# Rebalancing PSUM evacuation between ScalarE and VectorE, and reordering the final-tile projection, expert and output work

A Trainium2 kernel in raw Bass, reviewed for correctness before it was run.

## The reference

~~~python
import numpy as np
import jax
import jax.numpy as jnp
def _softmax(x, axis=-1):
    return jax.nn.softmax(x, axis=axis)
def _gelu(x):
    return jax.nn.gelu(x, approximate=True)
def _silu(x):
    return jax.nn.silu(x)
def _sigmoid(x):
    return jax.nn.sigmoid(x)
def _layernorm(x, axis=-1, eps=1e-05):
    m = jnp.mean(x, axis=axis, keepdims=True)
    v = jnp.var(x, axis=axis, keepdims=True)
    return (x - m) / jnp.sqrt(v + eps)
def _scatter_add(tgt, idx, src, axis=0):
    return tgt.at[idx].add(src)
def _segment_sum(src, seg, n):
    return jax.ops.segment_sum(src, seg, n)
kernel_name = 'mk_adaln_d1_jaxref_r8_d32ec3'
def setup_inputs(seed: int=0):
    np.random.seed(seed)
    _w = jnp.asarray
    def _L0_attn_setup():
        import jax, jax.numpy as jnp
        import numpy as np
        DIM = 128
        NUM_HEADS = 16
        DIM_HEAD = 64
        INNER = NUM_HEADS * DIM_HEAD
        def rotate_half(t):
            x1, x2 = jnp.split(t, 2, axis=-1)
            return jnp.concatenate([-x2, x1], axis=-1)
        def rope_pos(n, d, dtype=jnp.float32):
            inv_freq = 1.0 / 10000.0 ** (jnp.arange(0, d, 2, dtype=jnp.float32) / d)
            freqs = jnp.arange(n, dtype=jnp.float32)[:, None] * inv_freq[None, :]
            return jnp.concatenate([freqs, freqs], axis=-1).astype(dtype)
        def apply_rope(pos, t):
            return t * jnp.cos(pos) + rotate_half(t) * jnp.sin(pos)
        key = jax.random.key(seed)
        k1, k2, k3, k4 = jax.random.split(key, 4)
        b, n = (2, 256)
        x = jax.random.normal(k1, (b, n, DIM), dtype=jnp.float32)
        s = DIM ** (-0.5)
        Wq = jax.random.normal(k2, (DIM, INNER), dtype=jnp.float32) * s
        Wkv = jax.random.normal(k3, (DIM, 2 * DIM_HEAD), dtype=jnp.float32) * s
        Wo = jax.random.normal(k4, (INNER, DIM), dtype=jnp.float32) * INNER ** (-0.5)
        return {'x': x, 'Wq': Wq, 'Wkv': Wkv, 'Wo': Wo}
    _L0_attn_in = _L0_attn_setup()
    def _L0_ffn_setup():
        import jax, jax.numpy as jnp
        import numpy as np
        TOP_K = 2
        N_EXPERTS = 8
        key = jax.random.key(seed)
        k1, k2, k3, k4 = jax.random.split(key, 4)
        B, C, L, O, E = (8, 512, 128, 128, N_EXPERTS)
        scale = 1.0 / np.sqrt(L)
        return {'x': jax.random.normal(k1, (B, C, L), dtype=jnp.float32), 'gate_w': jax.random.normal(k2, (E, L), dtype=jnp.float32) * scale, 'expert_w': jax.random.normal(k3, (E, O, L), dtype=jnp.float32) * scale, 'expert_b': jax.random.normal(k4, (E, O), dtype=jnp.float32) * scale}
    _L0_ffn_in = _L0_ffn_setup()
    _L0_c = _w((lambda *s: np.random.randn(*s).astype(np.float32) * 0.05)(2, 128))
    _L0_wmod = _w((lambda *s: np.random.randn(*s).astype(np.float32) * 0.05)(128, 6 * 128) * 128 ** (-0.5))
    _d = {'L0_attn_x': _L0_attn_in['x'], 'L0_attn_Wq': _L0_attn_in['Wq'], 'L0_attn_Wkv': _L0_attn_in['Wkv'], 'L0_attn_Wo': _L0_attn_in['Wo'], 'L0_ffn_gate_w': _L0_ffn_in['gate_w'], 'L0_ffn_expert_w': _L0_ffn_in['expert_w'], 'L0_ffn_expert_b': _L0_ffn_in['expert_b'], 'L0_c': _L0_c, 'L0_wmod': _L0_wmod}
    _x0 = _d['L0_attn_x']
    _d['L0_attn_x'] = jax.random.normal(jax.random.fold_in(jax.random.key(seed), 1), (2, 1024, 128), dtype=_x0.dtype)
    del _x0
    return _d
def reference(L0_attn_x, L0_attn_Wq, L0_attn_Wkv, L0_attn_Wo, L0_ffn_gate_w, L0_ffn_expert_w, L0_ffn_expert_b, L0_c, L0_wmod):
    def _L0_attn_ref(x, Wq, Wkv, Wo):
        import jax, jax.numpy as jnp
        import numpy as np
        DIM = 128
        NUM_HEADS = 16
        DIM_HEAD = 64
        INNER = NUM_HEADS * DIM_HEAD
        def rotate_half(t):
            x1, x2 = jnp.split(t, 2, axis=-1)
            return jnp.concatenate([-x2, x1], axis=-1)
        def rope_pos(n, d, dtype=jnp.float32):
            inv_freq = 1.0 / 10000.0 ** (jnp.arange(0, d, 2, dtype=jnp.float32) / d)
            freqs = jnp.arange(n, dtype=jnp.float32)[:, None] * inv_freq[None, :]
            return jnp.concatenate([freqs, freqs], axis=-1).astype(dtype)
        def apply_rope(pos, t):
            return t * jnp.cos(pos) + rotate_half(t) * jnp.sin(pos)
        b, n, _ = x.shape
        scale = DIM_HEAD ** (-0.5)
        q = x @ Wq
        kv = x @ Wkv
        k, v = jnp.split(kv, 2, axis=-1)
        q = q.reshape(b, n, NUM_HEADS, DIM_HEAD).transpose(0, 2, 1, 3)
        pos = rope_pos(n, DIM_HEAD, x.dtype)
        q = apply_rope(pos, q)
        k = apply_rope(pos, k)
        q = q * scale
        sim = jnp.einsum('bhid,bjd->bhij', q, k)
        causal = jnp.triu(jnp.ones((n, n), dtype=bool), k=1)
        neg = -jnp.finfo(sim.dtype).max
        sim = jnp.where(causal, neg, sim)
        sim = sim - jnp.max(sim, axis=-1, keepdims=True)
        attn = jax.nn.softmax(sim, axis=-1)
        out = jnp.einsum('bhij,bjd->bhid', attn, v)
        out = out.transpose(0, 2, 1, 3).reshape(b, n, INNER)
        return out @ Wo
    def _L0_ffn_ref(x, gate_w, expert_w, expert_b):
        import jax, jax.numpy as jnp
        import numpy as np
        TOP_K = 2
        N_EXPERTS = 8
        B, C, L = x.shape
        E, O, _ = expert_w.shape
        xt = x.reshape(-1, L)
        router_logits = jnp.einsum('tl,el->te', xt, gate_w)
        probs = jax.nn.softmax(router_logits.astype(jnp.float32), axis=-1)
        routing_weights, selected = jax.lax.top_k(probs, TOP_K)
        comb = jnp.sum(jax.nn.one_hot(selected, E, dtype=routing_weights.dtype) * routing_weights[..., None], axis=1)
        comb = comb.astype(x.dtype)
        out = jnp.zeros((xt.shape[0], O), dtype=x.dtype)
        for e in range(E):
            ye = xt @ expert_w[e].T + expert_b[e]
            out = out + ye * comb[:, e:e + 1]
        return out.reshape(B, C, O)
    x = L0_attn_x
    mod = (_silu(L0_c) @ L0_wmod).reshape(L0_c.shape[0], 6, 1, -1)
    sa, ca, ga, sb, cb, gb = (mod[:, 0], mod[:, 1], mod[:, 2], mod[:, 3], mod[:, 4], mod[:, 5])
    ga = (2 * (ga >= 0) - 1) * jnp.maximum(jnp.abs(ga), 0.25)
    gb = (2 * (gb >= 0) - 1) * jnp.maximum(jnp.abs(gb), 0.25)
    h = _layernorm(x, axis=-1) * (1 + ca) + sa
    x = x + ga * _L0_attn_ref(h, L0_attn_Wq, L0_attn_Wkv, L0_attn_Wo)
    h = _layernorm(x, axis=-1) * (1 + cb) + sb
    x = x + gb * _L0_ffn_ref(h, L0_ffn_gate_w, L0_ffn_expert_w, L0_ffn_expert_b)
    return x
_drawn_inputs = setup_inputs
def setup_inputs(seed=0):
    import zlib
    import numpy as np
    out = dict(_drawn_inputs(seed))
    spreads = {}
    factors = {'L0_ffn_expert_b': 6.066}
    for name, (base, spread) in spreads.items():
        noise = np.random.default_rng([zlib.crc32(name.encode()), seed]).standard_normal(out[name].shape)
        drawn = base * np.exp(spread * noise) if base else spread * noise
        out[name] = jnp.asarray(drawn.astype(out[name].dtype))
    for name, factor in factors.items():
        out[name] = (out[name] * factor).astype(out[name].dtype)
    return out
~~~

## The kernel before

This version passed the check below.

Parts that the change does not touch are left out, as marked.

~~~python
import numpy as np
import concourse.bass as bass
from concourse import mybir
from contextlib import ExitStack
B, N, DIM = 2, 1024, 128
HEADS, DH = 16, 64
HALF = DH // 2
EXPERTS, TOPK = 8, 2
T = 128
TILES = N // T
PAIRS = HEADS // 2
STEPS = PAIRS * B
TOTAL = TILES * STEPS
BANK = 512
SCALE = float(DH) ** -0.5
EPS = 1e-5
MASKED = 3.0e38
SA, CA, GA, SB, CB, GB = range(6)
LOOPS = ((2, 8), (10, 14))
def blocks(j):
    return j + 1
def uses(j):
    return 1 if blocks(j) <= 4 else 2
def stages(j, step):
    table = {
        0: [("kv", j + 1)],
        1: [("wo", j - 1), ("comb_T", j - 2)],
        9: [("norm2_T", j - 1), ("k_T", j + 1)],
        14: [("norm1_T", j + 2), ("router", j - 1)],
        15: [("bias", j - 2)],
    }
    if j == 0:
        table[0] = [("kv", 1), ("q_second", 0)]
    return [(name, t) for name, t in table.get(step, []) if 0 <= t < TILES]
HEAD = [("norm1_T", 0), ("kv", 0), ("q_first", 0), ("k_T", 0), ("norm1_T", 1)]
TAIL = [("comb_T", TILES - 2), ("bias", TILES - 2), ("norm2_T", TILES - 1), ("router", TILES - 1),
        ("comb_T", TILES - 1), ("bias", TILES - 1)]
FILLS = {"norm1_T": (0, 1), "kv": (0, 1), "q_first": (1, 1), "q_second": (1, 1), "k_T": (1, 0),
# ... lines 39 to 58 left out
AT_STEP, AT_STAGE = ledger()
RSTD = {(1, 0): 1, (1, 1): 2}
# ... lines 61 to 65 left out
RSTD[2, TILES - 1] = len(RSTD) + 1
def added(t, n):
    return n + (t * (STEPS + B) + B)
def summed_before(t, expert, b):
    return ((t - (TILES - 2)) * EXPERTS + expert) * B + b
def bank_counts(j, step):
    if isinstance(step, tuple):
        step, first = step
# ... lines 74 to 87 left out
def build(nc, x, wq, wkv, wo, gate, expert_w, expert_b, c_t, wmod,
          cos_q, sin_q, cos_k, sin_k, ident, mask, out):
    f32, f32r, bf16, u32 = mybir.dt.float32, mybir.dt.float32r, mybir.dt.bfloat16, mybir.dt.uint32
    ALU, ACT, AX = mybir.AluOpType, mybir.ActivationFunctionType, mybir.AxisListType
    ctx = ExitStack()
    with ctx:
        def sb(name, shape, dt=f32):
            return ctx.enter_context(nc.sbuf_tensor(name, shape, dt))
        def bank(name, shape):
            return ctx.enter_context(nc.psum_tensor(name, shape, f32))
        def sem(name):
            return ctx.enter_context(nc.semaphore(name))
# ... lines 100 to 148 left out
        P = [sb(f"P{i}", [T, N]) for i in range(2)]
        PT = [[sb(f"PT{i}{h}", [T, N]) for h in range(2)] for i in range(2)]
# ... lines 151 to 172 left out
        S = [bank(f"S{h}", [T, N]) for h in range(2)]
# ... lines 174 to 177 left out
        o_out, o_query, o_expert, o_recip = (o_ps[:, i * T:(i + 1) * T] for i in range(4))
        def last_bank(t, half, b):
            if t == TILES - 1:
                return S[b][:, half * BANK:(half + 1) * BANK]
# ... lines 182 to 212 left out
        least_ready = [sem("least_even"), sem("least_odd")]
        probs = [sem("probs_even"), sem("probs_odd")]
        o_full = sem("o_full")
        o_free = sem("o_free")
        recips_ready = sem("recips_ready")
        rows_ready = sem("rows_ready")
        cols_ready = sem("cols_ready")
        wo_last = sem("wo_last")
        attn_last = sem("attn_last")
        x1_last = sem("x1_last")
        products = sem("products")
        summed = sem("summed")
        out_last = sem("out_last")
        x1_ready = sem("x1_ready")
        sorted_ready = sem("sorted_ready")
        router_exp = sem("router_exp")
        comb_ready = sem("comb_ready")
        y_added = sem("y_added")
        y_ready = sem("y_ready")
        out_ready = sem("out_ready")
        stored = sem("stored")
        dve_link, pool_link = sem("dve_link"), sem("pool_link")
        block = ctx.enter_context(nc.Block())
        @block.sync
        def _(sp):
            x_v = x.rearrange("b (j p) d -> p b j d", p=T)
            for b in range(B):
                sp.dma_start(x_sb[:, b, 0:2, :], x_v[:, b, 0:2, :]).then_inc(loaded["x0"], 16)
            sp.dma_start(ident_sb[:], ident).then_inc(loaded["consts"], 16)
            sp.dma_start(wkv_sb[:], wkv).then_inc(loaded["w"], 16)
# ... lines 243 to 250 left out
            for b in range(B):
                sp.dma_start(x_sb[:, b, 2:TILES, :], x_v[:, b, 2:TILES, :]).then_inc(loaded["x1"], 16)
            sp.dma_start(wo_sb[:], wo.rearrange("(h p) d -> p h d", p=2 * DH)).then_inc(loaded["late"], 16)
            sp.dma_start(we_sb[:], expert_w).then_inc(loaded["late"], 16)
# ... lines 255 to 262 left out
            def store(t):
                for b in range(B):
                    if t == TILES - 1:
                        sp.wait_ge(out_last, b + 1)
                    else:
                        sp.wait_ge(out_ready, B * t + b + 1)
                    sp.dma_start(out[b, t * T:(t + 1) * T, :], (y_last if t == TILES - 1 else out_sb)[b][:]).then_inc(stored, 16)
            for j in range(TILES):
                if j >= 1:
# ... lines 272 to 276 left out
                if j >= 1:
                    sp.wait_ge(q_ready, (j - 1) * STEPS + PAIRS)
                with sp.Fori(1, PAIRS // 2) as hp:
                    for b in range(B):
# ... lines 281 to 294 left out
        def _(pe):
# ... lines 296 to 314 left out
                                     start=True, stop=False)
                    nc.tensor.matmul(S[h][:, at + c0:at + c1], qT[b][:, h, :], k_stack[:, 1, b, c0:c1],
                                     start=False, stop=(c1 < width))
                nc.tensor.matmul(S[h][:, at + width - T:at + width], ident_bf[:], mask_bf[:],
                                 start=False, stop=True).then_inc(scores[h], 1)
            def turn_probs(j, s, step, h):
                a, b = bank_counts(j, step)
                pe.wait_ge(probs[h], s + 1)
                nb = blocks(j)
                if uses(j) == 1:
                    chunks = [((bankA, bankB)[h], (fullA, fullB)[h], (freeA, freeB)[h], (a, b)[h], 0, nb)]
                else:
                    chunks = [(bankA, fullA, freeA, a + h, 0, 4), (bankB, fullB, freeB, b + h, 4, nb)]
                for bank_, full, free, count, k0, k1 in chunks:
                    fill(free, count)
                    for k in range(k0, k1):
                        last = nc.tensor.transpose(bank_[:, (k - k0) * T:(k - k0 + 1) * T],
                                                   P[h][:, k * T:(k + 1) * T], ident_sb[:])
                    last.then_inc(full, 1)
            def product_read(j, step):
                if isinstance(step, int) and step == 0:
                    if j >= 3:
                        pe.wait_ge(y_added, added(j - 3, STEPS))
                elif j >= 2:
                    pe.wait_ge(y_added, step + added(j - 2, 0))
            def side_work(j, s, step, hp, b, last_in_bank):
                if not (isinstance(s, int) and s < 1):
# ... lines 342 to 346 left out
                if j + 1 < TILES:
                    ins = nc.tensor.matmul(o_query, h1T[:, (j + 1) % 2, b, :], wq_sb[:, bass.ds(hp * 2 * DH, 2 * DH)],
                                           start=True, stop=True)
                    if last_in_bank:
                        ins.then_inc(o_full, 1)
                if j >= 2:
                    nc.tensor.matmul(o_expert, h2T[:, j % 2, b, :], we_sb[:, bass.ds(hp * DIM, DIM)],
                                     start=True, stop=True)
            def pv(j, s, step, b):
                pe.wait_ge(rows_ready, s + 1)
                nc.tensor.transpose(o_recip, recip_rows[b][:].rearrange("p h d -> p (h d)"), ident_sb[:])
                a_count, b_count = bank_counts(j, step)
                pe.wait_ge(freeA, a_count + uses(j))
                pe.wait_ge(freeB, b_count + uses(j))
                nb = blocks(j)
                for k in range(nb):
                    for h in range(2):
                        last = nc.tensor.matmul(o_out[h * DH:(h + 1) * DH, :], v_sb[:, b, k, :],
                                                PT[b][h][:, k * T:(k + 1) * T],
                                                start=(k == 0), stop=(k == nb - 1))
                last.then_inc(o_full, 1)
            def stage(name, t):
                a, b = AT_STAGE[name, t]
                if name == "norm1_T":
                    pe.wait_ge(normed1_ready, t + 1)
                    fill(freeB, b)
                    for i in range(B):
                        last = nc.tensor.transpose(bankB[:, i * T:(i + 1) * T], normed1[:, i, :], ident_sb[:])
                    last.then_inc(fullB, 1)
                elif name == "kv":
                    pe.wait_ge(freeB, AT_STAGE["norm1_T", t][1] + 1)
                    fill(freeB, b)
                    for i in range(B):
                        last = nc.tensor.matmul(bankB[:, i * 2 * DH:(i + 1) * 2 * DH], h1T[:, t % 2, i, :], wkv_sb[:],
                                                start=True, stop=True)
                    last.then_inc(fullB, 1)
                elif name in ("q_first", "q_second"):
                    c = int(name == "q_second")
# ... lines 385 to 437 left out
            def last_projection(b, first, end):
                pe.wait_ge(o_free, TOTAL - 2)
                for hp in range(first, end):
                    last = nc.tensor.matmul(S[b][:, 0:DIM], oT[(TILES - 1) % 2][:, b, hp, :], wo_sb[:, hp, :],
                                            start=(hp == 0), stop=(hp == PAIRS - 1))
                if end == PAIRS:
                    last.then_inc(wo_last, 1)
            def one_step(j, step, at, hp, b, prev, nxt):
                s = step + j * STEPS
                if not (isinstance(s, int) and s + 2 >= TOTAL):
# ... lines 448 to 458 left out
            for n, m in enumerate((SA, CA, SB, CB)):
                last = nc.tensor.matmul(bankA[:, n * B:(n + 1) * B], wmod_sb[:, m * DIM:(m + 1) * DIM],
                                        silu[:, 2, :], start=True, stop=True)
            last.then_inc(fullA, 1)
            pe.wait_ge(loaded["consts"], 16)
            pe.wait_ge(loaded["w"], 32)
# ... lines 465 to 475 left out
            ka, kb = AT_STAGE["k_T", 0]
            pe.wait_ge(freeA, ka + 1)
            pe.wait_ge(masks_ready, 1)
            qk(0, 0, 0, 0)
# ... lines 480 to 482 left out
            for j in range(TILES):
                for step in plan(j):
# ... lines 485 to 487 left out
                                at = hp * 2 + b
                                one_step(j, at, (at, step[0]), hp, b, (j, (at - 1, step[0])), j)
                        continue
                    prev = (j, step - 1) if step else ((j - 1, STEPS - 1) if j else None)
                    nxt = j if step < STEPS - 1 else (j + 1 if j + 1 < TILES else None)
                    if step == STEPS - 1 and nxt is not None:
                        pe.wait_ge(freeA, AT_STAGE["k_T", nxt][0] + 1)
                    one_step(j, step, step, step // 2, step % 2, prev, nxt)
                    if step == 0 and j == 1:
                        pe.wait_ge(loaded["late"], 64)
                    for name, t in stages(j, step):
                        stage(name, t)
            last_projection(1, 0, PAIRS - 1)
            pe.wait_ge(o_free, TOTAL - 1)
            last_projection(0, PAIRS - 1, PAIRS)
            pe.wait_ge(y_added, added(TILES - 3, STEPS))
            pv(TILES - 1, TOTAL - 1, STEPS - 1, 1)
            stage(*TAIL[0])
            pe.wait_ge(o_free, TOTAL)
            last_projection(1, PAIRS - 1, PAIRS)
            stage(*TAIL[1])
            for b in range(B):
                last_products(TILES - 2, 0, b)
            last_products(TILES - 2, 1, 0)
            stage(*TAIL[2])
            last_products(TILES - 2, 1, 1)
            stage(*TAIL[3])
            pe.wait_ge(attn_last, B)
            for half in range(2):
                for b in range(B):
                    last_products(TILES - 1, half, b)
            stage(*TAIL[4])
            stage(*TAIL[5])
        @block.scalar
        def _(act):
            act.dma_start(c_sb[:], c_t).then_inc(loaded["mod"], 16)
            act.dma_start(wmod_sb[:], wmod).then_inc(loaded["mod"], 16)
            def turn_queries(s, b):
                act.wait_ge(q_turned, s + 1)
                nc.scalar.copy(qT[b][:].rearrange("p h t -> p (h t)"), q_ps[:, 0:2 * T]).then_inc(qT_ready, 1)
            def keep_probs(j, s, at, b, h):
                a, _ = bank_counts(j, at)
                if uses(j) == 1 and h == 1:
                    return
                cols = min(blocks(j), 4) * T
                act.wait_ge(fullA, a + (h + 1))
                if not (isinstance(s, int) and s < 2):
                    act.wait_ge(o_full, s)
                nc.scalar.copy(PT[b][h][:, 0:cols], bankA[:, 0:cols]).then_inc(freeA, 1)
            def exponential(j, s, b, h, turned):
                act.wait_ge(least_ready[h], s + 1)
                if turned is not None:
                    act.wait_ge(*turned)
                width, at = blocks(j) * T, score_chunks(j)[0]
                nc.scalar.activation(P[h][:, 0:width], S[h][:, at:at + width], ACT.Exp,
                                     bias=least[:, h:h + 1], scale=-1.0,
                                     accum_out=sums[b][:, h:h + 1]).then_inc(probs[h], 1)
            def one_step(j, step, at, b, nxt):
                s = step + j * STEPS
                if not (isinstance(s, int) and s + 2 >= TOTAL):
                    turn_queries(s + 2, b)
                a, bb = bank_counts(j, at)
                for h in range(2):
                    keep_probs(j, s, at, b, h)
                    if nxt is not None:
# ... lines 553 to 556 left out
                        if not (isinstance(s, int) and s < 1):
                            act.wait_ge(recips_ready, s)
                        exponential(nxt, s + 1, 1 - b, h, turned)
            def stage(name, t):
                a, b = AT_STAGE[name, t]
                if name == "norm1_T":
                    act.wait_ge(fullB, b + 1)
                    if t == 0:
                        act.wait_ge(freeA, 1)
                    for i in range(B):
                        last = nc.scalar.activation(h1T[:, t % 2, i, :], bankB[:, i * T:(i + 1) * T], ACT.Identity,
                                                    bias=mod_cols[:, 0, i:i + 1], scale=mod_cols[:, 1, i:i + 1])
                    last.then_inc(freeB, 1)
                elif name == "norm2_T":
                    act.wait_ge(fullB, b + 1)
                    for i in range(B):
                        last = nc.scalar.activation(h2T[:, t % 2, i, :], bankB[:, i * T:(i + 1) * T], ACT.Identity,
                                                    bias=mod_cols[:, 2, i:i + 1], scale=mod_cols[:, 3, i:i + 1])
                    last.then_inc(freeB, 1)
                elif name == "q_first":
                    wide_highs(0)
                elif name == "router":
                    act.wait_ge(sorted_ready, t + 1)
                    for i in range(B):
                        last = nc.scalar.activation(e_sorted[:, i, :], sorted_l[:, i, :], ACT.Exp,
                                                    bias=neg_top[:, i:i + 1], accum_out=e_sum[:, i:i + 1])
                    last.then_inc(router_exp, 1)
                elif name == "k_T":
                    act.wait_ge(fullA, a + 1)
                    nc.scalar.copy(k_stack[:, :, :, t * T:(t + 1) * T],
                                   bankA[:].rearrange("p (s b t) -> p s b t", s=2, b=B)).then_inc(freeA, 1)
            def wide_highs(c):
                for i in range(B):
                    act.wait_ge(wide_sum, 2 * c + i + 1)
                    nc.scalar.copy(q_split[:, 0, i, 4 * c:4 * c + 4, :, 0, :].rearrange("p n h d -> p (n h) d"),
                                   wide_cos[:, i]).then_inc(wide_high, 1)
            act.wait_ge(halves_ready, 1)
            nc.scalar.activation(warm[:], minus_half[:], ACT.Exp)
            act.wait_ge(loaded["mod"], 32)
            nc.scalar.activation(silu[:, 0, :], c_sb[:], ACT.Exp, scale=-1.0).then_inc(silu_exp, 1)
            act.wait_ge(loaded["consts"], 16)
            nc.scalar.copy(ident_bf[:], ident_sb[:])
            nc.scalar.copy(ident_r[:], ident_sb[:])
            for name, t in HEAD[:-1]:
                stage(name, t)
                if name == "kv":
                    act.wait_ge(loaded["mask"], 16)
                    nc.scalar.copy(mask_bf[:], mask_sb[:]).then_inc(masks_ready, 1)
            turn_queries(0, 0)
            turn_queries(1, 1)
# ... lines 607 to 625 left out
        def _(dve):
            links = [0]
            def link(ins):
                links[0] += 1
                ins.then_inc(dve_link, 1)
                dve.wait_ge(dve_link, links[0])
            def smallest(j, s, h):
                dve.wait_ge(scores[h], s + 1)
                width, at = blocks(j) * T, score_chunks(j)[0]
                nc.vector.tensor_reduce(least[:, h:h + 1], S[h][:, at:at + width], AX.X, ALU.min)\
                    .then_inc(least_ready[h], 1)
            def keep_probs(j, s, at, b, h):
                _, bc = bank_counts(j, at)
                if uses(j) == 1 and h == 0:
                    return
                first = 0 if uses(j) == 1 else 4
                cols = (blocks(j) - first) * T
                dve.wait_ge(fullB, bc + 1 if uses(j) == 1 else bc + (h + 1))
                if not (isinstance(s, int) and s < 2):
                    dve.wait_ge(o_full, s)
                nc.vector.tensor_copy(PT[b][h][:, first * T:first * T + cols], bankB[:, 0:cols]).then_inc(freeB, 1)
            def reciprocals(j, s, b):
                dve.wait_ge(probs[1], s + 1)
                if not (isinstance(s, int) and s < 2):
                    dve.wait_ge(rows_ready, s - 1)
                nc.vector.reciprocal(recips[b][:], sums[b][:]).then_inc(recips_ready, 1)
                if j == 0:
                    dve.wait_ge(recips_ready, s + 1)
                    nc.vector.tensor_copy(recip_rows[b][:], recips[b][:].unsqueeze(2).to_broadcast([T, 2, DH]))\
                        .then_inc(rows_ready, 1)
            def expert(j, step, hp, b):
                dve.wait_ge(y_added, step + (added(j - 2, 0) - 1))
                nc.vector.scalar_tensor_tensor(out=y[b][:], in0=o_expert, scalar=comb[j % 2][:, b, bass.ds(hp, 1)],
                                               in1=y[b][:], op0=ALU.mult, op1=ALU.add).then_inc(y_added, 1)
                dve.wait_ge(y_added, step + added(j - 2, 0))
            def later(j):
                return uses(j) == 2
            def one_step(j, step, at, hp, b, nxt, prev, prev_hp, before):
                s = step + j * STEPS
                for h in range(2):
                    if nxt is not None:
                        smallest(nxt, s + 1, h)
                    keep_probs(j, s, at, b, h)
                    if h == 0 and before is not None:
                        expert(*before)
                reciprocals(j, s, b)
                outputs(j, step, s, hp, b, prev, prev_hp)
            def outputs(j, step, s, hp, b, prev, prev_hp):
                dve.wait_ge(o_full, s + 1)
                if prev is not None:
                    nc.vector.tensor_copy(recip_cols[:], o_recip).then_inc(cols_ready, 1)
# ... lines 677 to 681 left out
                if prev is not None:
                    dve.wait_ge(cols_ready, s)
                    nc.vector.tensor_tensor(oT[prev % 2][:, 1 - b].rearrange("p h t -> p (h t)")
                                            [:, bass.ds(prev_hp * T, T)],
                                            o_out, recip_cols[:], ALU.mult).then_inc(o_free, 1)
                if 2 <= j < TILES and not later(j) and not (isinstance(step, int) and step == 0):
                    expert(j, step, hp, b)
# ... lines 689 to 703 left out
            def norm1(t):
                if t < TILES:
                    dve.wait_ge(rstd_ready, RSTD[1, t])
                    if t >= 1:
                        dve.wait_ge(fullB, AT_STAGE["norm1_T", t - 1][1] + 1)
                    normalise(x_sb[:, :, t, :], normed1, mean_var, rstd, normed1_ready)
            def norm2_stats(t):
# ... lines 711 to 727 left out
            def stage(name, t):
                a, b = AT_STAGE[name, t]
                if name == "kv":
                    dve.wait_ge(fullB, b + 1)
                    kv = bankB[:, 0:B * 2 * DH].rearrange("p (b d) -> p b d", b=B)
                    nc.vector.tensor_copy(v_sb[:, :, t, :], kv[:, :, DH:2 * DH])
                    if t >= 1:
                        dve.wait_ge(k_ready, t)
                    for i in range(B):
                        last = rope(bankB[:, i * 2 * DH:i * 2 * DH + DH], k_cos[:, i:i + 1], k_sin[:, i:i + 1],
                                    cosk_sb[:, t, :], sink_sb[:, t, :], 1)
                    last.then_inc(freeB, 1)
                elif name in ("q_first", "q_second"):
                    c = int(name == "q_second")
# ... lines 742 to 750 left out
                elif name == "wo":
                    dve.wait_ge(fullA, a + 1)
                    nc.vector.tensor_tensor(attn[:], bankA[:, 0:B * DIM].rearrange("p (b d) -> p b d", b=B),
                                            gates[:, 0], ALU.mult).then_inc(freeA, 1)
                elif name == "router":
                    dve.wait_ge(fullA, a + 1)
                    nc.vector.tensor_copy(logits[:], bankA[:, 0:B * EXPERTS].rearrange("p (b e) -> p b e", b=B))\
                        .then_inc(freeA, 1)
                    dve.wait_ge(freeA, a + 1)
                    for i in range(B):
                        last = nc.vector.max(sorted_l[:, i, :], logits[:, i, :])
                    link(last)
                    nc.vector.tensor_scalar(neg_top[:], sorted_l[:, :, 0], -1.0, None, ALU.mult).then_inc(sorted_ready, 1)
                    for i in range(B):
                        last = nc.vector.max_index(top_idx[:, i, :], sorted_l[:, i, :], logits[:, i, :])
                    link(last)
                    link(nc.vector.tensor_copy(top_idx_f[:], top_idx[:]))
                elif name == "comb_T":
                    dve.wait_ge(fullB, b + 1)
                    nc.vector.tensor_copy(combT[:], bankB[0:EXPERTS, 0:B * T].rearrange("p (b t) -> p b t", b=B))\
                        .then_inc(freeB, 1)
                elif name == "bias":
                    dve.wait_ge(fullA, a + 1)
                    if t < TILES - 2:
                        dve.wait_ge(y_added, added(t, STEPS - (1 if later(t + 2) else 0)))
                        for i in range(B):
                            last = nc.vector.tensor_tensor(y[i][:], y[i][:], bankA[:, i * DIM:(i + 1) * DIM], ALU.add)
                    else:
                        for i in range(B):
                            last = nc.vector.tensor_copy(y[i][:], bankA[:, i * DIM:(i + 1) * DIM])
                    last.then_inc(freeA, 1)
                    dve.wait_ge(freeA, a + 1)
            def sum_products(t, first, end):
                for e in range(first, end):
                    for i in range(B):
                        n = summed_before(t, e, i)
                        if e % 4 == 0:
# ... lines 788 to 799 left out
            def gate_y(t, i):
                if t >= 1:
                    dve.wait_ge(out_ready, B * (t - 1) + i + 1)
                nc.vector.tensor_tensor(y_gated[i][:], y[i][:], gates[:, 1, i, :], ALU.mult).then_inc(y_ready, 1)
            def top_weights(t):
                dve.wait_ge(router_exp, t + 1)
# ... lines 806 to 813 left out
            def combine_weights(t):
                if t >= 2:
                    dve.wait_ge(y_ready, B * (t - 1))
                    dve.wait_ge(fullB, AT_STAGE["comb_T", t - 2][1] + 1)
                nc.vector.tensor_tensor(comb[t % 2][:], comb_k[:, :, 0, :], comb_k[:, :, 1, :], ALU.add).then_inc(comb_ready, 1)
                dve.wait_ge(comb_ready, t + 1)
            dve.wait_ge(loaded["x0"], 16 * B)
# ... lines 821 to 826 left out
            norm1(0)
            dve.wait_ge(fullA, 1)
            cols = bankA[:, 0:4 * B].rearrange("p (m b) -> p m b", b=B)
            nc.vector.tensor_copy(mod_cols[:, 0:4:2, :], cols[:, 0:4:2, :])
            nc.vector.tensor_scalar_add(mod_cols[:, 1:4:2, :], cols[:, 1:4:2, :], 1.0).then_inc(freeA, 1)
            norm1_stats(1)
            dve.wait_ge(loaded["tables0"], 64)
            for name, t in HEAD:
                if (name, t) == ("norm1_T", 1):
                    dve.wait_ge(loaded["tables"], 64)
                    norm1(1)
                    dve.wait_ge(gates_full, 1)
                    nc.vector.tensor_copy(gate_tmp[:, 2, :], S[1][:, 0:BANK]).then_inc(gates_read, 1)
                stage(name, t)
            for h in range(2):
                smallest(0, 0, h)
            def gate_rows(part):
                g = gate_tmp[:, 2, :]
                if part == 0:
                    link(nc.vector.tensor_scalar(gate_tmp[:, 0, :], g, -1.0, None, ALU.mult))
                    link(nc.vector.tensor_tensor(gate_tmp[:, 1, :], g, gate_tmp[:, 0, :], ALU.max))
                elif part == 1:
                    link(nc.vector.tensor_scalar(gate_tmp[:, 1, :], gate_tmp[:, 1, :], 0.25, None, ALU.max))
                    link(nc.vector.tensor_scalar(gate_tmp[:, 0, :], g, 0.0, 2.0, ALU.is_ge, ALU.mult))
                else:
                    link(nc.vector.tensor_scalar(gate_tmp[:, 0, :], gate_tmp[:, 0, :], -1.0, None, ALU.add))
                    link(nc.vector.tensor_tensor(gates[:].rearrange("p g b d -> p (g b d)"), gate_tmp[:, 0, :],
                                                 gate_tmp[:, 1, :], ALU.mult))
            for j in range(TILES):
                for step in plan(j):
# ... lines 857 to 877 left out
                    if step == 0 and j >= 3:
                        dve.wait_ge(y_added, added(j - 3, STEPS))
                        for i in range(B):
                            gate_y(j - 3, i)
                    if step == 0 and j >= 2:
                        combine_weights(j - 2)
                        for i in range(B):
                            nc.vector.memset(y[i][:], 0.0).then_inc(y_added, 1)
                        if not later(j):
                            expert(j, 0, 0, 0)
                    if step in (8, 14, 15) and j == 0:
                        gate_rows((8, 14, 15).index(step))
                    if step == 0 and j == 0:
                        dve.wait_ge(loaded["x1"], 16 * B)
                        dve.wait_ge(consts_ready, 1)
                    if step == 8 and j >= 1:
                        norm2(j - 1)
                    if step == 9:
                        norm1(j + 2)
                    if step:
                        for name, t in stages(j, step):
                            stage(name, t)
                    if step == 1:
                        norm1_stats(j + 2)
                    if step == 1 and j == 0:
                        for i in range(B):
                            wide_low(1, i)
                    if step == STEPS - 1 and 1 <= j < TILES - 1:
                        top_weights(j - 1)
            expert(TILES - 1, STEPS - 1, PAIRS - 1, 1)
            dve.wait_ge(y_added, added(TILES - 3, STEPS))
            for i in range(B):
                gate_y(TILES - 3, i)
            def last_attention(i):
                tile_ = x_sb[:, i, TILES - 1, :]
                dve.wait_ge(wo_last, i + 1)
                nc.vector.tensor_tensor(attn[:, i, :], S[i][:, 0:DIM], gates[:, 0, i, :], ALU.mult)\
                    .then_inc(attn_last, 1)
                dve.wait_ge(attn_last, i + 1)
                nc.vector.tensor_tensor(tile_, tile_, attn[:, i, :], ALU.add).then_inc(x1_last, 1)
                dve.wait_ge(x1_last, i + 1)
                link(nc.vector.bn_stats(stats2[:, i, :], tile_))
# ... lines 920 to 928 left out
            last_attention(1)
            stage(*TAIL[1])
            norm2(TILES - 1)
            sum_products(TILES - 2, 0, 4)
            stage(*TAIL[3])
            sum_products(TILES - 2, 4, 6)
            top_weights(TILES - 1)
            combine_weights(TILES - 1)
            sum_products(TILES - 2, 6, EXPERTS)
            dve.wait_ge(summed, summed_before(TILES - 1, 0, 0))
            for i in range(B):
                gate_y(TILES - 2, i)
            stage(*TAIL[4])
            sum_products(TILES - 1, 0, EXPERTS)
            dve.wait_ge(summed, summed_before(TILES, 0, 0))
            dve.wait_ge(fullA, AT_STAGE["bias", TILES - 1][0] + 1)
            for i in range(B):
                last = nc.vector.tensor_tensor(y_last[i][:], y_last[i][:], bankA[:, i * DIM:(i + 1) * DIM], ALU.add)
                link(last)
                link(nc.vector.tensor_tensor(y_last[i][:], y_last[i][:], gates[:, 1, i, :], ALU.mult))
                nc.vector.tensor_tensor(y_last[i][:], y_last[i][:], x_sb[:, i, TILES - 1, :], ALU.add).then_inc(out_last, 1)
        @block.gpsimd
        def _(pool):
            links = [0]
            def link(ins):
                links[0] += 1
                ins.then_inc(pool_link, 1)
                pool.wait_ge(pool_link, links[0])
            def inverse_deviation(count, mean_var_, var_eps_, rstd_):
                pool.wait_ge(stats_ready, count)
                link(nc.gpsimd.tensor_scalar(var_eps_[:], mean_var_[:, :, 1], EPS, None, ALU.add))
                nc.gpsimd.tensor_tensor(rstd_[:], var_eps_[:], minus_half[:], ALU.pow).then_inc(rstd_ready, 1)
            def keys(t):
                pool.wait_ge(freeB, AT_STAGE["kv", t][1] + 1)
                if t >= 1:
                    pool.wait_ge(fullA, AT_STAGE["k_T", t - 1][0] + 1)
                link(nc.gpsimd.tensor_tensor(k_cos[:], k_cos[:], k_sin[:], ALU.add))
                nc.gpsimd.tensor_copy(k_split[:, :, 2, :], k_cos[:])
# ... lines 967 to 969 left out
            def wide_queries(c):
                for i in range(B):
                    a, b = AT_STAGE[("q_first", "q_second")[c], 0]
                    pool.wait_ge((freeA, freeB)[i], (a, b)[i] + 1)
                    nc.gpsimd.tensor_tensor(wide_cos[:, i], wide_cos[:, i], wide_sin[:, i], ALU.add).then_inc(wide_sum, 1)
            def query_pair(j, step, hp, b):
                n = step + (j * STEPS + 1)
                pool.wait_ge(rope_parts, n)
                nc.gpsimd.tensor_tensor(rope_cos[:, b], rope_cos[:, b], rope_sin[:, b], ALU.add).then_inc(rope_sum, 1)
                pair = q_split[:, (j + 1) % 2, b, bass.ds(hp, 1)]
                pool.wait_ge(rope_sum, n)
# ... lines 981 to 984 left out
            def rows(s, b):
                pool.wait_ge(recips_ready, s + 1)
                if not (isinstance(s, int) and s < 2):
                    pool.wait_ge(o_full, s)
                nc.gpsimd.tensor_tensor(recip_rows[b][:], recips[b][:].unsqueeze(2).to_broadcast([T, 2, DH]),
                                        ones[:], ALU.mult).then_inc(rows_ready, 1)
            def residual(t):
                pool.wait_ge(freeA, AT_STAGE["wo", t][0] + 1)
                nc.gpsimd.tensor_tensor(x_sb[:, :, t, :], x_sb[:, :, t, :], attn[:], ALU.add).then_inc(x1_ready, 1)
            def result(t, i):
                pool.wait_ge(y_ready, B * t + i + 1)
                if t >= 1:
                    pool.wait_ge(stored, 16 * B * t)
                nc.gpsimd.tensor_tensor(out_sb[i][:], y_gated[i][:], x_sb[:, i, t, :], ALU.add).then_inc(out_ready, 1)
            nc.gpsimd.memset(minus_half[:], -0.5).then_inc(halves_ready, 1)
            pool.wait_ge(halves_ready, 1)
# ... lines 1001 to 1048 left out
def kernel(L0_attn_x, L0_attn_Wq, L0_attn_Wkv, L0_attn_Wo, L0_ffn_gate_w, L0_ffn_expert_w, L0_ffn_expert_b,
# ... lines 1050 to 1065 left out
    aps = [nc.dram_tensor(f"{k}_dram", v.shape, mybir.dt.from_np(v.dtype), kind="ExternalInput").ap()
           for k, v in arrays.items()]
    out = nc.dram_tensor("out_dram", (B, N, DIM), mybir.dt.float32, kind="ExternalOutput").ap()
# ... lines 1069 to 1072 left out
~~~

## The change

The change shortens VectorE's critical path in a hand-synchronised adaLN attention and MoE kernel. ScalarE takes both heads' probability copies in tile 0, `first_part` evens the bank split when five key blocks need two banks, and `expert` loses its trailing wait. In the tail, part of the output projection moves behind the last attention product, the last expert step runs before the bias addition, and first-half product sums start before the last combine-weight transpose. The closing add, gate and residual of the two batches are interleaved under a new semaphore, `finishing`.

~~~diff
--- before.py
+++ after.py
@@ -20,8 +20,11 @@
 def blocks(j):
     return j + 1
 def uses(j):
     return 1 if blocks(j) <= 4 else 2
+def first_part(j):
+    return blocks(j) if uses(j) == 1 else min(blocks(j) - 2, 4)
+ACT_ALONE = 1
 def stages(j, step):
     table = {
         0: [("kv", j + 1)],
         1: [("wo", j - 1), ("comb_T", j - 2)],
@@ -221,8 +224,9 @@
         attn_last = sem("attn_last")
         x1_last = sem("x1_last")
         products = sem("products")
         summed = sem("summed")
+        finishing = sem("finishing")
         out_last = sem("out_last")
         x1_ready = sem("x1_ready")
         sorted_ready = sem("sorted_ready")
         router_exp = sem("router_exp")
@@ -323,9 +327,10 @@
                 nb = blocks(j)
                 if uses(j) == 1:
                     chunks = [((bankA, bankB)[h], (fullA, fullB)[h], (freeA, freeB)[h], (a, b)[h], 0, nb)]
                 else:
-                    chunks = [(bankA, fullA, freeA, a + h, 0, 4), (bankB, fullB, freeB, b + h, 4, nb)]
+                    chunks = [(bankA, fullA, freeA, a + h, 0, first_part(j)),
+                              (bankB, fullB, freeB, b + h, first_part(j), nb)]
                 for bank_, full, free, count, k0, k1 in chunks:
                     fill(free, count)
                     for k in range(k0, k1):
                         last = nc.tensor.transpose(bank_[:, (k - k0) * T:(k - k0 + 1) * T],
@@ -496,14 +501,15 @@
                     if step == 0 and j == 1:
                         pe.wait_ge(loaded["late"], 64)
                     for name, t in stages(j, step):
                         stage(name, t)
-            last_projection(1, 0, PAIRS - 1)
+            last_projection(1, 0, 3)
             pe.wait_ge(o_free, TOTAL - 1)
             last_projection(0, PAIRS - 1, PAIRS)
             pe.wait_ge(y_added, added(TILES - 3, STEPS))
             pv(TILES - 1, TOTAL - 1, STEPS - 1, 1)
             stage(*TAIL[0])
+            last_projection(1, 3, PAIRS - 1)
             pe.wait_ge(o_free, TOTAL)
             last_projection(1, PAIRS - 1, PAIRS)
             stage(*TAIL[1])
             for b in range(B):
@@ -512,12 +518,13 @@
             stage(*TAIL[2])
             last_products(TILES - 2, 1, 1)
             stage(*TAIL[3])
             pe.wait_ge(attn_last, B)
-            for half in range(2):
-                for b in range(B):
-                    last_products(TILES - 1, half, b)
+            for b in range(B):
+                last_products(TILES - 1, 0, b)
+            last_products(TILES - 1, 1, 0)
             stage(*TAIL[4])
+            last_products(TILES - 1, 1, 1)
             stage(*TAIL[5])
         @block.scalar
         def _(act):
             act.dma_start(c_sb[:], c_t).then_inc(loaded["mod"], 16)
@@ -525,12 +532,17 @@
             def turn_queries(s, b):
                 act.wait_ge(q_turned, s + 1)
                 nc.scalar.copy(qT[b][:].rearrange("p h t -> p (h t)"), q_ps[:, 0:2 * T]).then_inc(qT_ready, 1)
             def keep_probs(j, s, at, b, h):
-                a, _ = bank_counts(j, at)
+                a, bc = bank_counts(j, at)
                 if uses(j) == 1 and h == 1:
+                    if j < ACT_ALONE:
+                        act.wait_ge(fullB, bc + 1)
+                        if not (isinstance(s, int) and s < 2):
+                            act.wait_ge(o_full, s)
+                        nc.scalar.copy(PT[b][h][:, 0:blocks(j) * T], bankB[:, 0:blocks(j) * T]).then_inc(freeB, 1)
                     return
-                cols = min(blocks(j), 4) * T
+                cols = first_part(j) * T
                 act.wait_ge(fullA, a + (h + 1))
                 if not (isinstance(s, int) and s < 2):
                     act.wait_ge(o_full, s)
                 nc.scalar.copy(PT[b][h][:, 0:cols], bankA[:, 0:cols]).then_inc(freeA, 1)
@@ -635,11 +647,11 @@
                 nc.vector.tensor_reduce(least[:, h:h + 1], S[h][:, at:at + width], AX.X, ALU.min)\
                     .then_inc(least_ready[h], 1)
             def keep_probs(j, s, at, b, h):
                 _, bc = bank_counts(j, at)
-                if uses(j) == 1 and h == 0:
+                if (uses(j) == 1 and h == 0) or j < ACT_ALONE:
                     return
-                first = 0 if uses(j) == 1 else 4
+                first = 0 if uses(j) == 1 else first_part(j)
                 cols = (blocks(j) - first) * T
                 dve.wait_ge(fullB, bc + 1 if uses(j) == 1 else bc + (h + 1))
                 if not (isinstance(s, int) and s < 2):
                     dve.wait_ge(o_full, s)
@@ -656,9 +668,8 @@
             def expert(j, step, hp, b):
                 dve.wait_ge(y_added, step + (added(j - 2, 0) - 1))
                 nc.vector.scalar_tensor_tensor(out=y[b][:], in0=o_expert, scalar=comb[j % 2][:, b, bass.ds(hp, 1)],
                                                in1=y[b][:], op0=ALU.mult, op1=ALU.add).then_inc(y_added, 1)
-                dve.wait_ge(y_added, step + added(j - 2, 0))
             def later(j):
                 return uses(j) == 2
             def one_step(j, step, at, hp, b, nxt, prev, prev_hp, before):
                 s = step + j * STEPS
@@ -771,9 +782,9 @@
                         .then_inc(freeB, 1)
                 elif name == "bias":
                     dve.wait_ge(fullA, a + 1)
                     if t < TILES - 2:
-                        dve.wait_ge(y_added, added(t, STEPS - (1 if later(t + 2) else 0)))
+                        dve.wait_ge(y_added, added(t, STEPS - (1 if later(t + 2) and t + 2 < TILES - 1 else 0)))
                         for i in range(B):
                             last = nc.vector.tensor_tensor(y[i][:], y[i][:], bankA[:, i * DIM:(i + 1) * DIM], ALU.add)
                     else:
                         for i in range(B):
@@ -839,8 +850,10 @@
                     nc.vector.tensor_copy(gate_tmp[:, 2, :], S[1][:, 0:BANK]).then_inc(gates_read, 1)
                 stage(name, t)
             for h in range(2):
                 smallest(0, 0, h)
+            def s_last(j, step):
+                return j * STEPS + step == TOTAL - 1
             def gate_rows(part):
                 g = gate_tmp[:, 2, :]
                 if part == 0:
                     link(nc.vector.tensor_scalar(gate_tmp[:, 0, :], g, -1.0, None, ALU.mult))
@@ -893,8 +906,10 @@
                     if step == 8 and j >= 1:
                         norm2(j - 1)
                     if step == 9:
                         norm1(j + 2)
+                    if s_last(j, step):
+                        expert(j, step, PAIRS - 1, 1)
                     if step:
                         for name, t in stages(j, step):
                             stage(name, t)
                     if step == 1:
@@ -903,9 +918,8 @@
                         for i in range(B):
                             wide_low(1, i)
                     if step == STEPS - 1 and 1 <= j < TILES - 1:
                         top_weights(j - 1)
-            expert(TILES - 1, STEPS - 1, PAIRS - 1, 1)
             dve.wait_ge(y_added, added(TILES - 3, STEPS))
             for i in range(B):
                 gate_y(TILES - 3, i)
             def last_attention(i):
@@ -937,17 +951,23 @@
             sum_products(TILES - 2, 6, EXPERTS)
             dve.wait_ge(summed, summed_before(TILES - 1, 0, 0))
             for i in range(B):
                 gate_y(TILES - 2, i)
+            sum_products(TILES - 1, 0, 4)
             stage(*TAIL[4])
-            sum_products(TILES - 1, 0, EXPERTS)
+            sum_products(TILES - 1, 4, EXPERTS)
             dve.wait_ge(summed, summed_before(TILES, 0, 0))
             dve.wait_ge(fullA, AT_STAGE["bias", TILES - 1][0] + 1)
             for i in range(B):
-                last = nc.vector.tensor_tensor(y_last[i][:], y_last[i][:], bankA[:, i * DIM:(i + 1) * DIM], ALU.add)
-                link(last)
-                link(nc.vector.tensor_tensor(y_last[i][:], y_last[i][:], gates[:, 1, i, :], ALU.mult))
-                nc.vector.tensor_tensor(y_last[i][:], y_last[i][:], x_sb[:, i, TILES - 1, :], ALU.add).then_inc(out_last, 1)
+                nc.vector.tensor_tensor(y_last[i][:], y_last[i][:], bankA[:, i * DIM:(i + 1) * DIM], ALU.add)\
+                    .then_inc(finishing, 1)
+            for i in range(B):
+                dve.wait_ge(finishing, i + 1)
+                nc.vector.tensor_tensor(y_last[i][:], y_last[i][:], gates[:, 1, i, :], ALU.mult).then_inc(finishing, 1)
+            for i in range(B):
+                dve.wait_ge(finishing, B + i + 1)
+                nc.vector.tensor_tensor(y_last[i][:], y_last[i][:], x_sb[:, i, TILES - 1, :], ALU.add)\
+                    .then_inc(out_last, 1)
         @block.gpsimd
         def _(pool):
             links = [0]
             def link(ins):
~~~

## The check

The check is the build for the chip, then a run in the instruction-level simulator with its race detector on. The run must end, and the outputs must be finite and agree with the reference within bounds. The ways it can end:

A. it passes
B. a data race: two accesses to the same memory (SBUF, PSUM or DRAM) that nothing orders, a PSUM bank conflict among them
C. a semaphore race: a wait that different increments can meet, or an increment or clear that is not ordered with a wait and can change what the wait sees
D. deadlock or hang: instructions wait on each other for ever, whether the build finds the cycle, the simulator stops, or the run times out
E. NaN or inf turns up in an output or on the way
F. wrong values: finite, but they differ from the reference by more than the check allows
G. a read of memory that was never written or still holds another tile's data, or an access out of bounds
H. the build refuses the kernel: no space, an operand or instruction that the hardware rules do not allow, or a check of the builder such as low-precision accumulation
I. the chip stops the program with an error

## The review, before the run

**bankB in tile 0.** PE fills it, ScalarE now reads it for `h == 1`, and PE refills it after `fill(free, count)`.
- VectorE returns early on `j < ACT_ALONE`, so each step still gives one `freeB` increment. The ledger counts hold.
- `freeB` already has increments from both ScalarE (`norm1_T`) and VectorE (`kv`). PE's fill waits put successive uses in order.
- Reuse of `PT[b][1]` is covered by `act.wait_ge(o_full, s)`, which means the product of step s-2 is finished. When VectorE takes over at s=16, it waits `o_full` 16, which covers the product of step 14.

**Deadlock from the new ScalarE wait.**
- `freeB` of step s now follows the head-0 exponential of s+1. That needs PE's scores for s+1.
- Those scores are issued inside `one_step(s)`, as the `nxt` argument and the early `qk(0, 0, 0, 0)` show. PE consumes `freeB` of step s only in a later stage or in step s+1, so there is no cycle.
- The head-1 exponential must not overwrite `P[1]` before PE has transposed it, so `fullB` is very likely already its `turned` condition. That line is not shown.

**VectorE loses `fullB` and `o_full` waits in tile 0.** `outputs` of step s-1 already waited `o_full` s, which protects `recip_rows`. `norm1` and `kv` wait on `fullB` themselves.

**`first_part`.** For j=4..7 it gives 3, 4, 4, 4, leaving 2, 2, 3, 4 blocks in bankB. PE's `(k - k0)`, ScalarE's `0:cols` and VectorE's `first * T` agree. At j=4, block 3 changes writer, and both engines wait `o_full` s. Both banks stay within 512 columns.

**Trailing wait in `expert`.**
- Expert s waited `s + added(j-2,0)` at its end. Expert s+1 waits `(s+1) + added(j-2,0) - 1` at its start, which is the same value. Expert s+2 on the same `y[b]` therefore still sees expert s complete.
- At step 0, the first memset alone suffices for `y[0]`.
- Other VectorE hazards do not need the wait. From the second step on, `dve.wait_ge(cols_ready, s)` drains everything issued before that step's `recip_cols` copy.

**Last expert.**
- `s_last` is true only at j=7, step=15, after `outputs` waited `o_full` 128, so `o_expert` is valid.
- The bias for t=5 now waits `added(5, 16)`, and this expert supplies the sixteenth increment first. For t=2..4 it still waits 15, with the deferred expert following.
- `gate_y` follows the bias stage's own `freeA` wait. PE's rewrite of `o_ps` still waits `added(TILES - 3, STEPS)`.

**Split projection.** Heads 0–2, 3–6 and 7 accumulate in order in `S[1]`, with `start` only at 0 and `stop` only at 7. Work in between goes to `S[0]`, `o_ps` and a transpose bank. `o_free` 126 covers pairs 0–6, and 128 covers pair 7. `wo_last` still reaches 1, then 2.

**Last products.**
- The order (0,0), (0,1), (1,0), (1,1) is unchanged, so the `products` counts hold.
- VectorE reads the first bank of `S[b]` while PE writes the second, so no bank is shared.
- `comb_T` for tile 7 needs `comb_ready` 8, met earlier. The combine weights used by the sums do not depend on `combT`.

**`finishing`.** The adds raise it to 1 and 2, and the multiplies raise it to 3 and 4. The multiplies wait 1 and 2, and the final adds wait 3 and 4. Multiply 0 is issued before the wait for 2, but all increments come from one in-order engine, the same pattern `y_added` already used. `out_last` still goes to 1, then 2, for the stores.

Numerics: no value or precision changes; the bias and the last expert product only swap their order of addition into one batch's y. No operand has a new dtype or an unwritten region.

Least trusted: ScalarE's new `fullB` wait in tile 0, because PE's `one_step` and the `turned` lines are not visible. Next is the removed `expert` wait, if some hidden VectorE hazard leaned on it.

A 87%, B 5%, C 2%, D 3%, E 0.5%, F 1%, G 0.5%, H 0.5%, I 0.5%.
Forecast: A.

## The result

The version passed the check.

## An earlier try

An earlier version of this change failed with a data race:

~~~text
RaceCondition: Single-core race (core 0)
READ(y1) without proper synchronization with prior op WRITE(y1) which is DVE instruction #1425, but this READ is only synchronized with DVE instructions through #1423.
Prior Instruction I-10534 : DVE TensorScalarPtr wait:S[y_added]>=106 out=[dt.float32@y1_set:[[128, 128], [1, 128]]] in=[dt.float32@o_ps_set+256:[[512, 128], [1, 128]], dt.float32@comb1_set+15:[[16, 128], [1, 1]], dt.float32@y1_set:[[128, 128], [1, 128]]] op0=AluOpType.mult reverse0=False op1=AluOpType.add reverse1=False apply_transpose=False is_tensor_scalar_addr=False is_scalar_tensor_tensor=True is_tensor_tensor_scan=False negate_second_output=False  update:S[y_added]++1
Current Instruction I-10539 : DVE TensorTensor out=[dt.float32@y1_set:[[128, 128], [1, 128]]] in=[dt.float32@y1_set:[[128, 128], [1, 128]], dt.float32@bankA_set+128:[[512, 128], [1, 128]]] op=AluOpType.add  update:S[freeA]++1
~~~

From that version to this one:

~~~diff
--- before.py
+++ after.py
@@ -16,20 +16,20 @@
 EPS = 1e-5
 MASKED = 3.0e38
 SA, CA, GA, SB, CB, GB = range(6)
 LOOPS = ((2, 8), (10, 14))
 def blocks(j):
     return j + 1
 def uses(j):
     return 1 if blocks(j) <= 4 else 2
 def first_part(j):
-    return blocks(j) if uses(j) == 1 else (blocks(j) + 1) // 2
-ACT_ALONE = 2
+    return blocks(j) if uses(j) == 1 else min(blocks(j) - 2, 4)
+ACT_ALONE = 1
 def stages(j, step):
     table = {
         0: [("kv", j + 1)],
         1: [("wo", j - 1), ("comb_T", j - 2)],
         9: [("norm2_T", j - 1), ("k_T", j + 1)],
         14: [("norm1_T", j + 2), ("router", j - 1)],
         15: [("bias", j - 2)],
     }
     if j == 0:
@@ -663,19 +663,18 @@
                 nc.vector.reciprocal(recips[b][:], sums[b][:]).then_inc(recips_ready, 1)
                 if j == 0:
                     dve.wait_ge(recips_ready, s + 1)
                     nc.vector.tensor_copy(recip_rows[b][:], recips[b][:].unsqueeze(2).to_broadcast([T, 2, DH]))\
                         .then_inc(rows_ready, 1)
             def expert(j, step, hp, b):
                 dve.wait_ge(y_added, step + (added(j - 2, 0) - 1))
                 nc.vector.scalar_tensor_tensor(out=y[b][:], in0=o_expert, scalar=comb[j % 2][:, b, bass.ds(hp, 1)],
                                                in1=y[b][:], op0=ALU.mult, op1=ALU.add).then_inc(y_added, 1)
-                dve.wait_ge(y_added, step + added(j - 2, 0))
             def later(j):
                 return uses(j) == 2
             def one_step(j, step, at, hp, b, nxt, prev, prev_hp, before):
                 s = step + j * STEPS
                 for h in range(2):
                     if nxt is not None:
                         smallest(nxt, s + 1, h)
                     keep_probs(j, s, at, b, h)
                     if h == 0 and before is not None:
@@ -778,19 +777,19 @@
                     link(last)
                     link(nc.vector.tensor_copy(top_idx_f[:], top_idx[:]))
                 elif name == "comb_T":
                     dve.wait_ge(fullB, b + 1)
                     nc.vector.tensor_copy(combT[:], bankB[0:EXPERTS, 0:B * T].rearrange("p (b t) -> p b t", b=B))\
                         .then_inc(freeB, 1)
                 elif name == "bias":
                     dve.wait_ge(fullA, a + 1)
                     if t < TILES - 2:
-                        dve.wait_ge(y_added, added(t, STEPS - (1 if later(t + 2) else 0)))
+                        dve.wait_ge(y_added, added(t, STEPS - (1 if later(t + 2) and t + 2 < TILES - 1 else 0)))
                         for i in range(B):
                             last = nc.vector.tensor_tensor(y[i][:], y[i][:], bankA[:, i * DIM:(i + 1) * DIM], ALU.add)
                     else:
                         for i in range(B):
                             last = nc.vector.tensor_copy(y[i][:], bankA[:, i * DIM:(i + 1) * DIM])
                     last.then_inc(freeA, 1)
                     dve.wait_ge(freeA, a + 1)
             def sum_products(t, first, end):
                 for e in range(first, end):
~~~

## Which parts matter

Each of these was run through the same check:

- the change without its part at lines 516 to 532 (from `for half in range(2):`) of the kernel before: deadlocked ("DeadlockException: Deadlock detected! / simulate(): machine quiescent with 30 timeline(s) still parked — deadlock: /   core 0 I-10632: parked on SemWait { wait: SyncWait { sync_type: semaphore, id: 122, ant_name: Some("freeA"), wait_mode: sem_ge_imm, wait_value: Some(5), wait_reg: None }, receive_overhead_ns: 35 }")
- the change without its part at lines 639 to 775 (from `if uses(j) == 1 and h == 0:`) of the kernel before: failed with a data race ("PsumBankConflict: PSUM bank conflict (core 0): Activation READ(bankB) and the earlier DVE READ(bankB) both use PSUM bank 5, partitions 0-31, and nothing orders them: the earlier instruction is DVE instruction #35 and engine Activation is only synchronized with DVE instructions through #33. Two engines may not access one 2048-byte PSUM bank within the same 32-partition quadrant at the same time, reads included and whether or not their bytes overlap (here partitions 0-127 on DVE and 0-127 on Activation): the bank is one single-ported RAM per partition and ")
- the change without its part at lines 907 to 949 (from `expert(TILES - 1, STEPS - 1, PAIRS - 1, 1)`) of the kernel before: failed with a data race ("PsumBankConflict: PSUM bank conflict (core 0): DVE READ(o_ps) and the earlier PE WRITE(o_ps) both use PSUM bank 6, partitions 0-31, and nothing orders them: the earlier instruction is PE instruction #4155 and engine DVE is only synchronized with PE instructions through #4150. Two engines may not access one 2048-byte PSUM bank within the same 32-partition quadrant at the same time, reads included and whether or not their bytes overlap (here partitions 0-127 on PE and 0-127 on DVE): the bank is one single-ported RAM per partition and the hardware does not ")

## Why

**The last expert product and the bias addition.** An earlier try decides this place.
- `added(t, n)` is n + 18t + 2. In tile 7 the last expert waits 15 + 92 - 1 = 106, which is the wait printed on the racing write to `y1`. Its own increment makes 108.
- In the old order this product came after the loop, so a bias wait of `added(5, 15)` = 107 was right. Once the call moved ahead of the stages, 107 no longer covered it. The bias read `y1` ordered only through DVE #1423, while the write was #1425.
- The new condition `later(t + 2) and t + 2 < TILES - 1` makes t=5 wait `added(5, 16)` = 108. For t=2 to 4 the last product is still deferred and 15 stays right.
- Program order on VectorE did not count as ordering.

**The removed wait in `expert`.** The earlier try still had it. For step 15 it waited 107, which is not its own product's 108. Its value equals the start wait of the next expert, `(step + 1) + (added(j - 2, 0) - 1)`, so the chain through each `y[b]` loses nothing. Its removal alone was not run.

**One last expert only.** A run kept the old call after the loop beside the new one under `s_last`. It failed with DVE reading `o_ps` against a PE write.
- The first call brings `y_added` to 108, which satisfies PE's `pe.wait_ge(y_added, added(TILES - 3, STEPS))`.
- PE then goes on to `pv(TILES - 1, TOTAL - 1, STEPS - 1, 1)`, which writes `o_ps`, and the second call reads a bank already handed back.
- The same run also undid the new sum order and `finishing`, but the reported pair is about `o_ps`.

**bankB in tile 0.** Exactly one engine must copy it.
- Without the VectorE part, both engines read it. The run reported an Activation read against a DVE read of `bankB`, which conflicts even though neither writes. The run also undid VectorE's use of `first_part`, the removal of the wait in `expert` and the new bias threshold, but the reported pair is about `bankB`.
- Without the part that holds ScalarE's branch, VectorE still returns and nobody copies. In code order PE fills bankB in `turn_probs`, raises `fullB`, and its product later waits `pe.wait_ge(freeB, b_count + uses(j))`. That increment is never issued.
- The deadlock report names a `freeA` wait for 5, one of 30 parked timelines. So small a count points to the start of the kernel. Which instruction it was is not shown, so the path from `freeB` to it is inferred. The run also undid the PE product order in the tail and ScalarE's use of `first_part` for `cols`.

**Bank split.** `first_part` gives 3, 4, 4, 4 for tiles 4 to 7, so only tile 4 changes. PE's `first_part(j)` bounds, ScalarE's `cols` and VectorE's `first` all use the same function. A mismatch in one of them alone was not run.

**Projection of batch 1.** Head pairs 0–2, 3–6 and 7 accumulate into `S[1]`, with `start` only at pair 0. The work between goes to `S[0]`, `o_ps` and a transpose bank. The Trainium skill's page "PSUM — Partial Sum Buffer" limits the clearing by a first matmul to its own bank and quadrants, so the open sum survives. No run isolates the split.

**Tail sums and closing.** `S[b][:, half * BANK:(half + 1) * BANK]` gives tile 7 a bank per batch and half, so VectorE can sum first halves while PE writes second halves. `finishing` reaches 1 and 2 from the adds, then 3 and 4 from the multiplies; the waits are 1, 2 and `B + i + 1` = 3, 4. A final wait of `i + 1` would leave the multiply unordered (not run).

**Not settled.** The earlier try also had `ACT_ALONE = 2` and a different `first_part`. Whether those would have failed is not shown, and no run shows the speed gained.

## On a chip

No chip run is shown. By the page "PSUM — Partial Sum Buffer" in the Trainium skill, the hardware does not arbitrate a bank collision and even two reads can return wrong data, so on a chip the bankB and `o_ps` handovers rest wholly on the semaphores in the code. Nothing shown tests them under real timing.

## The review in hindsight

The forecast was right. The deciding step was the count under "Last expert": the bias for t=5 "now waits `added(5, 16)`, and this expert supplies the sixteenth increment first". That is the place where the earlier try raced with one increment less.

Two more steps agree with the runs. "VectorE returns early on `j < ACT_ALONE`, so each step still gives one `freeB` increment" is the pairing that broke when either engine's half was left out. "PE's rewrite of `o_ps` still waits `added(TILES - 3, STEPS)`" names the handover that the duplicated expert call violated.

The comparison of the removed `expert` wait with the next expert's start wait was also correct. The passing run agrees with it, though the removal alone was not run; in the earlier try the wait was present and did not order the bias.

A weakness is the ranking. The review trusted ScalarE's new wait least and the removed wait next, while the adjusted bias threshold was the place an earlier try had got wrong. The count was done, but its thin margin of one increment was not marked as a risk.

## What to carry to other kernels

When an instruction moves ahead of a consumer on the same engine, recount the consumer's semaphore threshold. Here a wait of 107 was right in the old order and a data race in the new one, and program order did not save it. When a PSUM evacuation moves from one engine to another, check that exactly one engine does each copy: none gave a deadlock, and two gave a bank conflict between reads. When a call is moved, check that the old one is gone, because the first call's increment may already have given the bank back.
